# A change to a kernel

A Trainium2 kernel in raw Bass. Each change is traced through the code before it is run; then its result is given, and at the end why.

## The inputs

From the reference program:

~~~python
kernel_name = 'mk_adj_resnorm_d4_adj_r2_6f4469'
~~~

The reference program's inputs, by name, type and shape:

~~~text
x: float32 [8, 1024, 128]
adj: int32 [8, 1024, 1024]
L0_gnn_W: float32 [256, 128]
L0_gnn_b: float32 [128]
L1_gnn_W: float32 [128, 128]
L1_gnn_b: float32 [128]
L1_gnn_a: float32 [256]
L2_gnn_W: float32 [128, 128]
L2_gnn_a: float32 [256, 1]
L3_gnn_att_W: float32 [128, 128]
L3_gnn_W0: float32 [128, 128]
L3_gnn_b0: float32 [128]
L3_gnn_W1: float32 [128, 128]
L3_gnn_b1: float32 [128]
~~~

## The kernel

This version passes the check below. Parts that the changes do not touch are left out, as marked.

~~~python
import concourse.bass as bass
from concourse import mybir
from contextlib import ExitStack
F32 = mybir.dt.float32
BF16 = mybir.dt.bfloat16
I32 = mybir.dt.int32
U32 = mybir.dt.uint32
U8 = mybir.dt.uint8
ALU = mybir.AluOpType
ACT = mybir.ActivationFunctionType
AX = mybir.AxisListType
P = 128
# ... lines 13 to 15 left out
GROUP = 4
TOP = 32
# ... lines 18 to 20 left out
class Signal:
    def __init__(self, ctx, nc, name, per, unit=1, ahead=0):
        self.sem = ctx.enter_context(nc.semaphore(name))
        self.per, self.unit, self.ahead = per, unit, ahead
    def at(self, b, k):
        return b * (self.per * self.unit) + (k + self.ahead) * self.unit
    def raised_by(self, instruction):
        return instruction.then_inc(self.sem, self.unit)
class Steps:
    def __init__(self, eng):
        self.settle = eng.drain
    def done(self, instruction):
# ... lines 33 to 45 stand in the diff
    B, N, C = x.shape
    T = N // P
    PAIRS = T // 2
    G = N // GROUP
    GP = P // GROUP
    LOOPED = B - 2
# ... lines 52 to 56 left out
    with ExitStack() as ctx:
# ... lines 58 to 61 left out
        def signal(name, per, unit=1, ahead=0):
            return Signal(ctx, nc, name, per, unit, ahead)
        ident = sb("ident", [P, P])
        ident_bf = sb("ident_bf", [P, P], BF16)
        ones = sb("ones", [P, P])
        pack_w = sb("pack_w", [P, GP], BF16)
        group_key = sb("group_key", [P, G])
        w0_sb = sb("w0_sb", [P, 2, P])
        b0_row = sb("b0_row", [1, P])
# ... lines 71 to 82 left out
        adj_bf = sb("adj_bf", [P, 2, N], BF16)
        adj_u8 = [sb(f"adj_u8{i}", [P, T, N], U8) for i in range(2)]
        adj_t = [sb(f"adj_t{i}", [P, T, N], BF16) for i in range(2)]
# ... lines 86 to 89 left out
        keys = sb("keys", [P, 2, G])
# ... lines 91 to 94 left out
        members = sb("members", [P, 2, GROUP, TOP])
# ... lines 96 to 99 left out
        rows = sb("rows", [P, T, SAMPLES], U32)
        gathered = sb("gathered", [P, RING, SAMPLES * C])
        pooled = sb("pooled", [P, T, C])
        xs = [sb(f"xs{i}", [P, T, C]) for i in range(2)]
        xt = sb("xt", [P, N])
# ... lines 105 to 110 left out
        pooled_t = probs_t[:, 0, :]
# ... lines 112 to 115 left out
        head = xt[:, :].rearrange("p (t c) -> p t c", t=T)
# ... lines 117 to 139 left out
        turn = ps("turn", [P, T, P], BF16)
# ... lines 141 to 143 left out
        low, high = big[:, 0:N], big[:, N:2 * N]
        low_t = low.rearrange("p (t c) -> p t c", t=T)
        high_t = high.rearrange("p (t c) -> p t c", t=T)
        heads = big[:, :].rearrange("p (t c) -> p t c", t=T)
        side_t = side[:, :].rearrange("p (t c) -> p t c", t=T)
        halves = [slice(0, 512), slice(512, 1024)]
# ... lines 150 to 156 left out
        out_stored = signal("out_stored", 1, 16, ahead=1)
        adj_converted = signal("adj_converted", T)
        adj_narrowed = signal("adj_narrowed", T)
        adj_turned = signal("adj_turned", T)
        adj_t_ready = signal("adj_t_ready", T)
        packed_ready = signal("packed_ready", PAIRS)
        packed_read = signal("packed_read", PAIRS)
        rows_ready = signal("rows_ready", PAIRS)
# ... lines 165 to 175 stand in the diff
        x_normed = signal("x_normed", 4, ahead=1)
        x_normed2 = signal("x_normed2", 4)
        cols_psum = signal("cols_psum", 2)
# ... lines 179 to 206 left out
        att_tanh = signal("att_tanh", 2 * T, ahead=1)
# ... lines 208 to 211 left out
        loads = [(w0_sb[:, :, :], w0.rearrange("(h p) o -> p h o", p=P)),
                 (b0_row[:, :], b0.rearrange("(a c) -> a c", a=1)),
# ... lines 214 to 223 left out
        def _(sp):
            def load_adj(b, t):
                if not (isinstance(b, int) and b == 0 and t < 2):
                    sp.wait_ge(adj_narrowed.sem, adj_narrowed.at(b, t - 1))
                adj_loaded[t % 2].raised_by(sp.dma_start(adj_in[:, t % 2, :], adj_tiles[b, t]))
            def load_x(b, slot):
                if not (isinstance(b, int) and b < 2):
                    sp.wait_ge(out_stored.sem, out_stored.at(b - 1, 0))
                sp.dma_start(xs[slot][:, :, :], x_tiles[b]).then_inc(x_loaded[slot].sem, 16)
# ... lines 233 to 242 stand in the diff
            sp.sem_inc(out_stored.sem, out_stored.unit)
            for t in range(2):
                load_adj(0, t)
            for dst, src in loads:
                with nc.allow_non_contiguous_dma(reason="small weights"):
# ... lines 248 to 256 stand in the diff
            for b in range(LOOPED, B):
                graph(b, b % 2, False)
            sp.wait_ge(out_stored.sem, out_stored.at(B, 0))
        @block.gpsimd
        def _(pool):
            nc.gpsimd.memset(ident[:, :], 0.0).then_inc(consts, 1)
            nc.gpsimd.memset(pack_w[:, :], 0.0).then_inc(consts, 1)
            nc.gpsimd.memset(ones[:, :], 1.0).then_inc(consts, 1)
# ... lines 265 to 267 left out
            nc.gpsimd.affine_select(out=ident[:, :], in_=ident[:, :], compare_op=ALU.not_equal, fill=1.0,
# ... lines 269 to 276 left out
            def gather(b, t):
                if t % 2 == 0:
                    pool.wait_ge(rows_ready.sem, rows_ready.at(b, t // 2 + 1))
                if not (isinstance(b, int) and b == 0 and t < RING):
                    pool.wait_ge(rows_pooled.sem, rows_pooled.at(b, t - RING + 1))
                pool.sem_inc(gathers_begun, 1)
                for k in range(SAMPLES):
                    rows_gathered[t % RING].raised_by(pool.indirect_dma_start(
                        out=gathered[:, t % RING, k * C:(k + 1) * C], out_offset=None, in_=x_rows,
                        in_offset=bass.IndirectOffsetOnAxis(ap=rows[:, t, k:k + 1], axis=0),
                        bounds_check=B * N - 1, oob_is_err=False))
            for t in range(T):
                gather(0, t)
            with pool.Fori(1, B) as b:
                for t in range(T):
# ... lines 292 to 298 stand in the diff
                    act.wait_ge(adj_loaded[t % 2].sem, adj_loaded[t % 2].at(b, t // 2 + 1))
                    adj_converted.raised_by(nc.scalar.activation(
# ... lines 301 to 309 stand in the diff
                act.wait_ge(x_turned.sem, x_turned.at(b, layer + 1))
                xt_ready.raised_by(nc.scalar.activation(xt[:, :], low, ACT.Copy, accum_out=x_sum[:, 0:1]))
            def norm_half(b, slot, layer):
                act.wait_ge(norm_scale.sem, norm_scale.at(b, layer + 1))
                for t in range(T // 2, T):
                    if layer == 3 and t == T - 1:
                        act.wait_ge(x_normed.sem, x_normed.at(b, 4))
# ... lines 317 to 323 stand in the diff
                sum_ready.raised_by(nc.scalar.copy(value_sum[:, 0:C], side[0:1, 512:512 + C]))
                act.wait_ge(shifts_ready.sem, shifts_ready.at(b, layer))
                act.wait_ge(row_psum.sem, row_psum.at(b, layer))
                nc.scalar.activation(col_gain[:, :], col_gap[:, :], ACT.Exp, scale=NEG_SLOPE - 1.0,
                                     bias=col_shift[:, 0:1])
                row_gain_ready.raised_by(nc.scalar.activation(row_gain[:, :], low, ACT.Exp, scale=1.0 - NEG_SLOPE,
                                                              bias=row_shift[:, 0:1]))
                value_gain_ready.raised_by(nc.scalar.activation(
                    values[:, :, C:C + 1].rearrange("p t a -> p (t a)"), col_gap[:, :], ACT.Exp))
                act.wait_ge(value_gain_ready.sem, value_gain_ready.at(b, layer))
                act.wait_ge(z_psum.sem, z_psum.at(b, layer))
                for t in range(T):
# ... lines 336 to 342 stand in the diff
                    nc.scalar.activation(relu_part[:, t, :], heads[:, t, 0:C], ACT.Relu, scale=recip[:, t:t + 1])
                    last = nc.scalar.activation(exp_part[:, t, :], heads[:, t, 0:C], ACT.Exp,
# ... lines 345 to 367 stand in the diff
                act.wait_ge(xw_psum.sem, xw_psum.at(b, 1))
                xw_ready.raised_by(nc.scalar.copy(values[:, :, 0:C], low_t))
                for t in range(T + 2):
                    if t < T:
                        act.wait_ge(row_max.sem, row_max.at(b, t + 1))
                        if t >= 3:
                            act.wait_ge(att_turned.sem, att_turned.at(b, t - 2))
                        att_exp.raised_by(nc.scalar.activation(work[:, t % 3, :], (low, high)[t % 2], ACT.Exp,
                                                               bias=neg_max[:, t:t + 1]))
# ... lines 377 to 387 stand in the diff
                                                                scale=recip[:, t:t + 1]))
                    if step == 0:
                        act.wait_ge(y_turned.sem, y_turned.at(b, 1))
# ... lines 391 to 399 stand in the diff
            act.wait_ge(setup_psum, 1)
            for l in range(2):
                nc.scalar.copy(gat_wt[l][:, :], side[:, l * P:(l + 1) * P])
            nc.scalar.copy(score_bias[:, 0:1], side[:, 256:257])
            nc.scalar.mul(neg_score_bias[:, 0:1], side[:, 256:257], -1.0)
            nc.scalar.mul(score_bias[:, 1:2], side[:, 256:257], 0.0)
            nc.scalar.mul(neg_score_bias[:, 1:2], side[:, 256:257], 0.0).then_inc(setup_done, 1)
            act.wait_ge(setup_psum, 2)
            for l in range(2):
# ... lines 409 to 417 stand in the diff
            for b in range(LOOPED, B):
                graph(b, b % 2, False)
        @block.tensor
        def _(pe):
            def transposes(dst, src):
# ... lines 423 to 437 stand in the diff
                    pe.wait_ge(adj_t_ready.sem, adj_t_ready.at(b, t + 1))
                    for j in range(T):
                        last = nc.tensor.matmul(packed[:, t % 2, j * GP:(j + 1) * GP],
# ... lines 441 to 446 stand in the diff
                                            stop=bias_row is None)
                    if bias_row is not None:
                        last = nc.tensor.matmul(dst[:, t, :], ones[0:1, :], bias_row, start=False, stop=True)
                return last
            def turn_x(b, slot, layer):
                x_turned.raised_by(transposes(low, xs[slot]))
                pe.wait_ge(xt_ready.sem, xt_ready.at(b, layer + 1))
# ... lines 454 to 460 stand in the diff
                for t in range(T):
                    last = nc.tensor.matmul(side[:, 2 * t:2 * t + 2], xt[:, t * P:(t + 1) * P],
                                            gat_srow[l][:, :, 0], start=True, stop=True)
                cols_psum.raised_by(last)
                w = gat_wt[0] if l == 0 else gat_w[1]
                last = nc.tensor.matmul(side[0:1, 512:512 + C], x_sum[:, 0:1], w[:, :], start=True, stop=(l == 1))
                if l == 0:
                    last = nc.tensor.matmul(side[0:1, 512:512 + C], n_nodes[:, :], b1_row[:, :], start=False,
                                            stop=True)
                sum_psum.raised_by(last)
                for half in halves:
                    last = nc.tensor.matmul(low[:, half], gat_srow[l][:, 0, :], xt[:, half], start=True, stop=True)
                row_psum.raised_by(last)
                pe.wait_ge(lanes_ready.sem, lanes_ready.at(b, layer))
                pe.wait_ge(sum_ready.sem, sum_ready.at(b, layer))
                lanes_turned.raised_by(nc.tensor.transpose(side[0:2, 512:512 + P], lane_top[:, :], ident[:, :]))
                project(high_t, w[:, :], b1_row[:, :] if l == 0 else None, range(T // 2))
                pe.wait_ge(tops_ready.sem, tops_ready.at(b, layer))
                tops_spread.raised_by(nc.tensor.matmul(side[:, 1020:1022], ones[0:2, :], both_diag[:, :],
                                                       start=True, stop=True))
                z_psum.raised_by(project(high_t, w[:, :], b1_row[:, :] if l == 0 else None, range(T // 2, T)))
                pe.wait_ge(row_gain_ready.sem, row_gain_ready.at(b, layer))
                pe.wait_ge(z_ready.sem, z_ready.at(b, layer))
                for t in range(T):
                    nc.tensor.matmul(heads[:, t, 0:C + 1], iso_row[:, t * P:(t + 1) * P], value_sum[:, :],
                                     start=(t % 2 == 0), stop=False, skip_group_check=True)
                for j in range(T):
                    pe.wait_ge(gat_probs.sem, gat_probs.at(b, l * T + j + 1))
                    for t in range(T):
                        last = nc.tensor.matmul(heads[:, t, 0:C + 1], probs_t[:, j, t * P:(t + 1) * P],
                                                values[:, j, :], start=False, stop=(j == T - 1),
# ... lines 492 to 503 stand in the diff
                x_turned.raised_by(transposes(low, xs[slot]))
                pe.wait_ge(rows_ready.sem, rows_ready.at(b, PAIRS))
                for t in range(T):
# ... lines 507 to 528 stand in the diff
                    last = nc.tensor.matmul(high[:, half], watt_sb[:, :], xt[:, half], start=True, stop=True)
                q_psum.raised_by(last)
                xw_psum.raised_by(project(low_t, w3_sb[0][:, :], b3_row[0][:, :]))
                pe.wait_ge(q_ready.sem, q_ready.at(b, 1))
                pe.wait_ge(xw_ready.sem, xw_ready.at(b, 1))
                for t in range(T + 2):
                    if t < T:
                        if t >= 2:
                            pe.wait_ge(att_exp.sem, att_exp.at(b, t - 1))
                        for half in halves:
                            last = nc.tensor.matmul((low, high)[t % 2][:, half], queries[:, t * P:(t + 1) * P],
                                                    xt[:, half], start=True, stop=True)
                        logits_psum.raised_by(last)
                    if t >= 2:
                        pe.wait_ge(att_masked.sem, att_masked.at(b, t - 1))
                        if t >= 3:
                            pe.wait_ge(att_t_ready.sem, att_t_ready.at(b, t - 2))
                        for m in range(T):
# ... lines 547 to 556 stand in the diff
                        if t % 4 == 3:
                            att_heads.raised_by(last)
                    if step == 0:
                        pe.wait_ge(att_tanh.sem, att_tanh.at(b, T))
                        y_turned.raised_by(transposes(high, head))
# ... lines 562 to 569 stand in the diff
            for l in range(2):
                nc.tensor.transpose(side[:, l * P:(l + 1) * P], gat_w[l][:, :], ident[:, :])
# ... lines 572 to 576 left out
            for l in range(2):
                w = gat_w[0] if l == 0 else gat_wt[1]
                for h in range(2):
                    last = nc.tensor.matmul(high[:, (2 * l + h) * P:(2 * l + h + 1) * P], w[:, :],
# ... lines 581 to 589 stand in the diff
            for b in range(LOOPED, B):
                graph(b, b % 2, False)
        @block.vector
        def _(dve):
            steps = Steps(dve)
            done, settle, link = steps.done, steps.settle, steps.link
            def bc(ap, shape):
                return ap.to_broadcast(shape)
            def top_32(dst, src):
                for k in range(0, TOP, 8):
# ... lines 600 to 602 left out
                                                         in_values=src[i], imm_value=0.0))
                        settle()
# ... lines 605 to 611 stand in the diff
                nc.vector.tensor_scalar(connected[slot][:, two], degree[slot][:, two], 0.0, None, ALU.is_gt)
                nc.vector.tensor_scalar(pool_floor[slot][:, two], degree[slot][:, two], float(SAMPLES), LOWEST,
                                        ALU.is_gt, ALU.mult)
                for i in range(2):
                    done(nc.vector.scalar_tensor_tensor(out=keys[:, i, :], in0=packed[:, i, :], scalar=0.0,
                                                        in1=group_key[:, :], op0=ALU.is_gt, op1=ALU.mult))
                settle()
# ... lines 619 to 624 stand in the diff
                for bit in range(GROUP):
                    done(nc.vector.tensor_scalar(top_bit[:, bit, :, :], top_int[:, :, :], bit, 1,
                                                 ALU.logical_shift_right, ALU.bitwise_and))
                settle()
                for bit in range(GROUP):
                    done(nc.vector.scalar_tensor_tensor(out=members[:, :, bit, :], in0=top_base[:, :, :],
                                                        scalar=float(bit), in1=top_bit[:, bit, :, :],
                                                        op0=ALU.subtract, op1=ALU.mult))
                settle()
                top_32(top_members, [members[:, i, :, :].rearrange("p g k -> p (g k)") for i in range(2)])
                first = top_members[:, :, 0:SAMPLES]
                link(nc.vector.scalar_tensor_tensor(out=missing[:, :, :], in0=first, scalar=0.0,
                                                    in1=bc(top_members[:, :, 0:1], [P, 2, SAMPLES]),
                                                    op0=ALU.is_equal, op1=ALU.mult))
                link(nc.vector.tensor_tensor(row_f[:, :, :], missing[:, :, :], first, ALU.add))
                link(nc.vector.tensor_scalar(row_f[:, :, :], row_f[:, :, :], -1.0, float(N), ALU.mult, ALU.add))
                rows_ready.raised_by(nc.vector.tensor_scalar(rows[:, two, :], row_f[:, :, :], float(N - 1),
                                                             row_base[:, 0:1], ALU.min, ALU.add))
                if pair == PAIRS - 1:
                    dve.wait_ge(rows_ready.sem, rows_ready.at(b, PAIRS))
                    link(nc.vector.tensor_scalar(row_base[:, :], row_base[:, :], float(N), None, ALU.add))
            def pool_tile(b, slot, t):
                ring = rows_gathered[t % RING]
                dve.wait_ge(ring.sem, ring.at(b, (t // RING + 1) * SAMPLES))
                if t == 0 and not (isinstance(b, int) and b == 0):
                    dve.wait_ge(pooled_turned.sem, pooled_turned.at(b, 0))
                link(nc.vector.tensor_reduce(
                    pooled[:, t, :], gathered[:, t % RING, :].rearrange("p (k c) -> p c k", k=SAMPLES), AX.X, ALU.max))
# ... lines 653 to 658 stand in the diff
                settle()
                for t in range(T):
                    done(nc.vector.bn_aggr(moments[:, t, :], stats[:, t, :]))
                settle()
                link(nc.vector.tensor_scalar(spread[:, :], moments[:, :, 1], EPS, None, ALU.add))
                link(nc.vector.tensor_scalar(guess[:, :], spread[:, :].bitcast(I32), 1, None,
                                             ALU.logical_shift_right))
                link(nc.vector.tensor_scalar(rstd[:, :].bitcast(I32), guess[:, :], -1.0, RSQRT_GUESS,
                                             ALU.mult, ALU.add))
                for _ in range(3):
                    link(nc.vector.tensor_tensor(error[:, :], rstd[:, :], rstd[:, :], ALU.mult))
                    link(nc.vector.scalar_tensor_tensor(out=error[:, :], in0=error[:, :], scalar=-0.5,
                                                        in1=spread[:, :], op0=ALU.mult, op1=ALU.mult))
                    link(nc.vector.scalar_tensor_tensor(out=rstd[:, :], in0=error[:, :], scalar=1.5,
                                                        in1=rstd[:, :], op0=ALU.add, op1=ALU.mult))
                norm_scale.raised_by(nc.vector.scalar_tensor_tensor(
                    out=offset[:, :], in0=moments[:, :, 0], scalar=-1.0, in1=rstd[:, :],
                    op0=ALU.mult, op1=ALU.mult))
                for t in range(T // 2):
# ... lines 678 to 684 stand in the diff
                lanes_ready.raised_by(nc.vector.tensor_reduce(lane_top[:, :], cols, AX.X, ALU.max))
                dve.wait_ge(lanes_turned.sem, lanes_turned.at(b, layer))
                link(nc.vector.tensor_reduce(both_top[:, :], side[0:2, 512:512 + P], AX.X, ALU.max))
                tops_ready.raised_by(nc.vector.tensor_scalar(both_diag[:, :], ident[0:2, 0:2], both_top[:, 0:1],
                                                             None, ALU.mult))
                dve.wait_ge(tops_spread.sem, tops_spread.at(b, layer))
                link(nc.vector.tensor_scalar(neg_top[:, :], side[:, 1021:1022], -1.0, neg_score_bias[:, l:l + 1],
                                             ALU.mult, ALU.add))
                done(nc.vector.tensor_scalar(col_gap[:, :], cols[:, 1, :], score_bias[:, l:l + 1], neg_top[:, 0:1],
                                             ALU.add, ALU.add))
                link(nc.vector.tensor_scalar(crest[:, :], side[:, 1020:1021], neg_top[:, 0:1], 0.0,
                                             ALU.subtract, ALU.max))
                nc.vector.tensor_scalar(row_shift[:, :], crest[:, :], neg_top[:, 0:1], NEG_SLOPE - 1.0,
                                        ALU.add, ALU.mult)
                shifts_ready.raised_by(nc.vector.tensor_scalar(col_shift[:, :], crest[:, :], NEG_SLOPE - 1.0, None,
                                                               ALU.mult))
                dve.wait_ge(row_gain_ready.sem, row_gain_ready.at(b, layer))
                for j in range(T):
# ... lines 703 to 709 stand in the diff
                for h in range(2):
                    tiles = slice(4 * h, 4 * h + 4)
                    dve.wait_ge(elu_ready.sem, elu_ready.at(b, 2 * l + h + 1))
                    link(nc.vector.scalar_tensor_tensor(out=xs[slot][:, tiles, :], in0=relu_part[:, tiles, :],
                                                        scalar=-1.0, in1=xs[slot][:, tiles, :],
                                                        op0=ALU.add, op1=ALU.add))
                    link(nc.vector.scalar_tensor_tensor(out=xs[slot][:, tiles, :], in0=exp_part[:, tiles, :],
                                                        scalar=1.0, in1=xs[slot][:, tiles, :],
# ... lines 718 to 737 stand in the diff
                        row_max.raised_by(nc.vector.tensor_reduce(neg_max[:, t:t + 1], (low, high)[t % 2], AX.X,
                                                                  ALU.max, negate=True))
                    if t >= 1:
                        dve.wait_ge(att_exp.sem, att_exp.at(b, t))
                        att_masked.raised_by(nc.vector.scalar_tensor_tensor(
                            out=work[:, (t - 1) % 3, :], in0=adj_u8[slot][:, t - 1, :],
                            scalar=isolated[slot][:, t - 1:t], in1=work[:, (t - 1) % 3, :],
                            op0=ALU.add, op1=ALU.mult, accum_out=row_sum[:, t - 1:t]))
# ... lines 746 to 757 stand in the diff
                    nc.vector.tensor_copy(gat_arep[l][:, h, :], bc(gat_a[l][:, h:h + 1], [P, P]))
            nc.vector.tensor_copy(b1_rep, bc(b1_col[:, 0:1], [P, P])).then_inc(reps_ready, 1)
            x_normed.raised_by(nc.vector.memset(row_base[:, :], 0.0))
# ... lines 761 to 770 stand in the diff
                graph(two * 2 + 1, 1, True)
            for b in range(LOOPED, B):
# ... lines 773 to 775 left out
def kernel(**inputs):
# ... lines 777 to 782 left out
    for name in _INS:
        a = _np.ascontiguousarray(inputs[name])
        arrays[f"in_{name}_dram"] = a
        args.append(nc.dram_tensor(f"in_{name}_dram", a.shape, _mybir.dt.from_np(a.dtype), kind="ExternalInput").ap())
    out = nc.dram_tensor("out_0_dram", inputs["x"].shape, _mybir.dt.float32, kind="ExternalOutput").ap()
# ... lines 788 to 790 left out
~~~

## The check

Each version is built for the chip and then run in the instruction-level simulator with its race detector on. The run must end, and the outputs must be finite and agree with the reference within bounds. A version can fail by a data race, a semaphore race, a deadlock, NaN or inf, wrong values, a read of memory that it has not written, or a refusal by the build. The simulator fills memory that was never written with NaN and refuses most reads of bytes that still belong to an earlier tile. The race detector takes semaphore waits and drains, with what follows from them, as order. Queue order serves between TensorE's matmuls and transposes, except in the row-tile case below; on another engine it does not order a compute instruction's write after an earlier compute instruction's read, whatever the distance. It also counts as data races, when nothing orders them, two engines on one PSUM bank and 32-partition quadrant, reads included; two matmuls from different row tiles of one tiling mode into one bank and quadrant; and two Pool instructions in which different Q7 cores both read or both write the same 16 partitions, the cores being counted from each operand's start partition. A wait on an engine's compute instruction covers its earlier compute instructions. Most reads of SBUF or PSUM bytes last written under another tensor's name are refused, padding included.

## Change 1, to the kernel above

~~~diff
--- before.py
+++ after.py
@@ -33,13 +33,15 @@
         pass
     def link(self, instruction):
         self.settle()
-FEED = {1: [(1, 1)], 3: [(1, 2)], 5: [(1, 3)], 8: [(2, 0)]}
-SIDE = {2: [("search", 1, 1), ("pool", 1, 0)],
-        4: [("search", 1, 2), ("pool", 1, 1)],
-        5: [("pool", 1, 2)],
-        6: [("search", 1, 3), ("pool", 1, 3)],
-        7: [("pool", 1, 4)],
-        8: [("pool", 1, 5), ("search", 2, 0), ("pool", 1, 6), ("pool", 1, 7)]}
+FEED = {0: (1, 2), 1: (1, 3), 2: (2, 0), 3: (2, 1)}
+SIDE = {"layer 0": [("keys", 1, 1), ("members", 1, 1)],
+        "gat 1": [("keys", 1, 2)],
+        "gat 1 heads": [("pool", 1, 0), ("members", 1, 2)],
+        "gat 2": [("keys", 1, 3), ("pool", 1, 1)],
+        "gat 2 heads": [("members", 1, 3), ("pool", 1, 2)],
+        "attention": [("pool", 1, 3), ("pool", 1, 4)],
+        "steps": [("keys", 2, 0), ("members", 2, 0), ("pool", 1, 5)],
+        "end": [("pool", 1, 6), ("pool", 1, 7)]}
 def exists(b, ahead, graphs, in_loop):
     return in_loop or b + ahead < graphs
 def build_graph_layers(nc, x, adj, w0, b0, w1, b1, a1, w2, a2, watt, w3a, b3a, w3b, b3b, out):
@@ -165,11 +167,11 @@
         rows_gathered = [signal(f"rows_gathered{i}", T // RING * SAMPLES, 16) for i in range(RING)]
         gathers_begun = ctx.enter_context(nc.semaphore("gathers_begun"))
         rows_pooled = signal("rows_pooled", T)
-        pooled_turned = signal("pooled_turned", 1)
-        pooled_t_ready = signal("pooled_t_ready", 1)
+        pooled_turned = signal("pooled_turned", 2)
+        pooled_t_ready = signal("pooled_t_ready", 2)
         x_turned = signal("x_turned", 4)
         xt_ready = signal("xt_ready", 4)
-        sage_psum = signal("sage_psum", 1)
+        sage_psum = signal("sage_psum", 2)
         iso_turned = signal("iso_turned", 1)
         iso_ready = signal("iso_ready", 1)
         norm_scale = signal("norm_scale", 4)
@@ -233,10 +235,10 @@
             def graph(b, slot, in_loop):
                 if exists(b, 1, B, in_loop):
                     load_x(b + 1, 1 - slot)
-                    for t in range(2, T):
+                    for t in range(6, T):
                         load_adj(b + 1, t)
                 if exists(b, 2, B, in_loop):
-                    for t in range(2):
+                    for t in range(6):
                         load_adj(b + 2, t)
                 sp.wait_ge(x_normed2.sem, x_normed2.at(b, 4))
                 out_stored.raised_by(sp.dma_start(out_tiles[b], xs[slot][:, :, :]))
@@ -248,9 +250,9 @@
                     sp.dma_start(dst, src).then_inc(weights, 16)
             for t in range(2, T):
                 load_adj(0, t)
-            for t in range(2):
+            load_x(0, 0)
+            for t in range(6):
                 load_adj(1, t)
-            load_x(0, 0)
             with sp.Fori(0, LOOPED // 2) as two:
                 graph(two * 2, 0, True)
                 graph(two * 2 + 1, 1, True)
@@ -292,7 +294,7 @@
                     gather(b, t)
         @block.scalar
         def _(act):
-            def feed(b, slot, pair, reused):
+            def convert(b, slot, pair, reused=False):
                 if pair == 0 and reused:
                     act.wait_ge(att_masked.sem, att_masked.at(b - 2, T))
                 for t in (2 * pair, 2 * pair + 1):
@@ -301,9 +303,17 @@
                         adj_bf[:, t % 2, :], adj_in[:, t % 2, :], ACT.Copy,
                         accum_out=degree[slot][:, t:t + 1]))
                     adj_narrowed.raised_by(nc.scalar.copy(adj_u8[slot][:, t, :], adj_in[:, t % 2, :]))
-                for t in (2 * pair, 2 * pair + 1):
-                    act.wait_ge(adj_turned.sem, adj_turned.at(b, t + 1))
-                    adj_t_ready.raised_by(nc.scalar.copy(adj_t[slot][:, :, t * P:(t + 1) * P], turn[:, :, :]))
+            def take_turned(b, slot, t):
+                act.wait_ge(adj_turned.sem, adj_turned.at(b, t + 1))
+                adj_t_ready.raised_by(nc.scalar.copy(adj_t[slot][:, :, t * P:(t + 1) * P], turn[:, :, :]))
+            def feed(b, slot, layer, part, in_loop):
+                ahead, pair = FEED[layer]
+                if exists(b, ahead, B, in_loop):
+                    if part == 0:
+                        convert(b + ahead, (slot + ahead) % 2, pair, ahead == 2)
+                    else:
+                        for t in (2 * pair, 2 * pair + 1):
+                            take_turned(b + ahead, (slot + ahead) % 2, t)
             def take_xt(b, layer):
                 if layer == 0 and not (isinstance(b, int) and b == 0):
                     act.wait_ge(x_normed.sem, x_normed.at(b, 0))
@@ -317,7 +327,7 @@
                     last = nc.scalar.activation(xs[slot][:, t, :], xs[slot][:, t, :], ACT.Identity,
                                                 scale=rstd[:, t:t + 1], bias=offset[:, t:t + 1])
                 x_normed2.raised_by(last)
-            def gat(b, slot, layer, between):
+            def gat(b, slot, layer, in_loop):
                 l = layer - 1
                 take_xt(b, layer)
                 act.wait_ge(sum_psum.sem, sum_psum.at(b, layer))
@@ -336,7 +346,8 @@
                     last = nc.scalar.activation(values[:, t, 0:C], high_t[:, t, :], ACT.Copy,
                                                 scale=values[:, t, C:C + 1])
                 z_ready.raised_by(last)
-                between()
+                if layer == 1:
+                    feed(b, slot, layer, 0, in_loop)
                 for t in range(T):
                     if t % 2 == 0:
                         act.wait_ge(gat_recip.sem, gat_recip.at(b, (l * T + t) // 2 + 1))
@@ -345,23 +356,21 @@
                                                 scale=recip[:, t:t + 1])
                     if t % 4 == 3:
                         elu_ready.raised_by(last)
+                if layer == 1:
+                    feed(b, slot, layer, 1, in_loop)
                 norm_half(b, slot, layer)
             def graph(b, slot, in_loop):
-                def point(n):
-                    for ahead, pair in FEED.get(n, []):
-                        if exists(b, ahead, B, in_loop):
-                            feed(b + ahead, (slot + ahead) % 2, pair, ahead == 2)
                 take_xt(b, 0)
-                act.wait_ge(pooled_turned.sem, pooled_turned.at(b, 1))
-                pooled_t_ready.raised_by(nc.scalar.copy(pooled_t, high))
                 act.wait_ge(iso_turned.sem, iso_turned.at(b, 1))
                 iso_ready.raised_by(nc.scalar.copy(iso_row[:, :], side[0:1, :]))
+                for h in range(2):
+                    act.wait_ge(pooled_turned.sem, pooled_turned.at(b, h + 1))
+                    pooled_t_ready.raised_by(nc.scalar.copy(pooled_t[:, halves[h]], high[:, halves[h]]))
+                feed(b, slot, 0, 0, in_loop)
+                feed(b, slot, 0, 1, in_loop)
                 norm_half(b, slot, 0)
-                point(1)
-                gat(b, slot, 1, lambda: point(2))
-                point(3)
-                gat(b, slot, 2, lambda: point(4))
-                point(5)
+                gat(b, slot, 1, in_loop)
+                gat(b, slot, 2, in_loop)
                 take_xt(b, 3)
                 act.wait_ge(q_psum.sem, q_psum.at(b, 1))
                 q_ready.raised_by(nc.scalar.mul(queries[:, :], high, float(C) ** -0.5))
@@ -377,11 +386,13 @@
                     if t >= 2:
                         act.wait_ge(att_turned.sem, att_turned.at(b, t - 1))
                         att_t_ready.raised_by(nc.scalar.copy(probs_t[:, :, (t - 2) * P:(t - 1) * P], side_t))
-                point(6)
+                feed(b, slot, 2, 0, in_loop)
                 act.wait_ge(recip_ready.sem, recip_ready.at(b, 1))
                 for step in range(2):
                     src = (low_t, high_t)[step]
                     for t in range(T):
+                        if step == 0 and t % 4 == 0 and exists(b, 2, B, in_loop):
+                            take_turned(b + 2, slot, 2 * FEED[2][1] + t // 4)
                         if t % 4 == 0:
                             act.wait_ge(att_heads.sem, att_heads.at(b, 2 * step + t // 4 + 1))
                         att_tanh.raised_by(nc.scalar.activation(head[:, t, :], src[:, t, :], ACT.Tanh,
@@ -391,9 +402,9 @@
                         y_ready.raised_by(nc.scalar.copy(xt[:, :], high))
                         act.wait_ge(xw_psum.sem, xw_psum.at(b, 2))
                         xw_ready.raised_by(nc.scalar.copy(values[:, :, 0:C], low_t))
-                        point(7)
+                        feed(b, slot, 3, 0, in_loop)
+                feed(b, slot, 3, 1, in_loop)
                 norm_half(b, slot, 3)
-                point(8)
             act.wait_ge(consts, N_CONST)
             att_tanh.raised_by(nc.scalar.copy(ident_bf[:, :], ident[:, :]))
             nc.scalar.copy(group_key[:, :], group_key_i).then_inc(setup_done, 1)
@@ -409,9 +420,10 @@
                 last = nc.scalar.copy(gat_srow[l][:, :, :], high[:, l * 2 * P:(l + 1) * 2 * P].rearrange(
                     "p (h c) -> p h c", h=2))
             last.then_inc(setup_done, 1)
-            for pair in range(PAIRS):
-                feed(0, 0, pair, False)
-            feed(1, 1, 0, False)
+            for b, pair in [(0, pair) for pair in range(PAIRS)] + [(1, 0), (1, 1)]:
+                convert(b, b, pair)
+                for t in (2 * pair, 2 * pair + 1):
+                    take_turned(b, b, t)
             with act.Fori(0, LOOPED // 2) as two:
                 graph(two * 2, 0, True)
                 graph(two * 2 + 1, 1, True)
@@ -423,15 +435,14 @@
                 for t in range(T):
                     last = nc.tensor.transpose(dst[:, t * P:(t + 1) * P], src[:, t, :], ident[:, :])
                 return last
-            def feed(b, slot, pair):
-                for t in (2 * pair, 2 * pair + 1):
-                    pe.wait_ge(adj_converted.sem, adj_converted.at(b, t + 1))
-                    if not (isinstance(b, int) and b == 0 and t == 0):
-                        pe.wait_ge(adj_t_ready.sem, adj_t_ready.at(b, t))
-                    for j in range(T):
-                        last = nc.tensor.transpose(turn[:, j, :], adj_bf[:, t % 2, j * P:(j + 1) * P],
-                                                   ident_bf[:, :])
-                    adj_turned.raised_by(last)
+            def turn_adj(b, slot, t):
+                pe.wait_ge(adj_converted.sem, adj_converted.at(b, t + 1))
+                if not (isinstance(b, int) and b == 0 and t == 0):
+                    pe.wait_ge(adj_t_ready.sem, adj_t_ready.at(b, t))
+                for j in range(T):
+                    last = nc.tensor.transpose(turn[:, j, :], adj_bf[:, t % 2, j * P:(j + 1) * P], ident_bf[:, :])
+                adj_turned.raised_by(last)
+            def pack(b, slot, pair):
                 if not (isinstance(b, int) and b == 0 and pair == 0):
                     pe.wait_ge(packed_read.sem, packed_read.at(b, pair))
                 for t in (2 * pair, 2 * pair + 1):
@@ -441,6 +452,14 @@
                                                 adj_t[slot][:, j, t * P:(t + 1) * P], pack_w[:, :],
                                                 start=True, stop=True)
                 packed_ready.raised_by(last)
+            def feed_pair(b, slot, pair):
+                turn_adj(b, slot, 2 * pair)
+                turn_adj(b, slot, 2 * pair + 1)
+                pack(b, slot, pair)
+            def feed(b, slot, layer, in_loop):
+                ahead, pair = FEED[layer]
+                if exists(b, ahead, B, in_loop):
+                    feed_pair(b + ahead, (slot + ahead) % 2, pair)
             def project(dst, w, bias_row, tiles=range(T)):
                 for t in tiles:
                     last = nc.tensor.matmul(dst[:, t, :], xt[:, t * P:(t + 1) * P], w, start=True,
@@ -454,7 +473,7 @@
             def normed(b, layer):
                 pe.wait_ge(x_normed.sem, x_normed.at(b, layer))
                 pe.wait_ge(x_normed2.sem, x_normed2.at(b, layer))
-            def gat(b, slot, layer, between):
+            def gat(b, slot, layer, in_loop):
                 l = layer - 1
                 normed(b, layer)
                 turn_x(b, slot, layer)
@@ -492,12 +511,9 @@
                                                 skip_group_check=True)
                         if j == T - 1 and t % 2 == 1:
                             gat_heads.raised_by(last)
-                between()
+                if layer == 1:
+                    feed(b, slot, layer, in_loop)
             def graph(b, slot, in_loop):
-                def point(n):
-                    for ahead, pair in FEED.get(n, []):
-                        if exists(b, ahead, B, in_loop):
-                            feed(b + ahead, (slot + ahead) % 2, pair)
                 pe.wait_ge(x_loaded[slot].sem, x_loaded[slot].at(b, 2 - slot))
                 if not (isinstance(b, int) and b == 0):
                     pe.wait_ge(att_tanh.sem, att_tanh.at(b, 0))
@@ -507,22 +523,27 @@
                     last = nc.tensor.transpose(side[0:1, t * P:(t + 1) * P], isolated[slot][:, t:t + 1],
                                                ident[:, :])
                 iso_turned.raised_by(last)
-                pe.wait_ge(rows_pooled.sem, rows_pooled.at(b, T))
-                pooled_turned.raised_by(transposes(high, pooled))
                 pe.wait_ge(xt_ready.sem, xt_ready.at(b, 1))
-                pe.wait_ge(pooled_t_ready.sem, pooled_t_ready.at(b, 1))
-                for t in range(T):
-                    nodes = slice(t * P, (t + 1) * P)
-                    nc.tensor.matmul(low_t[:, t, :], xt[:, nodes], w0_sb[:, 0, :], start=True, stop=False)
-                    nc.tensor.matmul(low_t[:, t, :], pooled_t[:, nodes], w0_sb[:, 1, :], start=False, stop=False)
-                    last = nc.tensor.matmul(low_t[:, t, :], ones[0:1, :], b0_row[:, :], start=False, stop=True)
-                sage_psum.raised_by(last)
-                point(1)
+                for t in range(T):
+                    nc.tensor.matmul(low_t[:, t, :], xt[:, t * P:(t + 1) * P], w0_sb[:, 0, :],
+                                     start=(t % 4 == 0), stop=False, skip_group_check=True)
+                    nc.tensor.matmul(low_t[:, t, :], ones[0:1, :], b0_row[:, :], start=False, stop=False,
+                                     skip_group_check=True)
+                for h in range(2):
+                    tiles = range(4 * h, 4 * h + 4)
+                    pe.wait_ge(rows_pooled.sem, rows_pooled.at(b, 4 * h + 4))
+                    for t in tiles:
+                        last = nc.tensor.transpose(high[:, t * P:(t + 1) * P], pooled[:, t, :], ident[:, :])
+                    pooled_turned.raised_by(last)
+                    pe.wait_ge(pooled_t_ready.sem, pooled_t_ready.at(b, h + 1))
+                    for t in tiles:
+                        last = nc.tensor.matmul(low_t[:, t, :], pooled_t[:, t * P:(t + 1) * P], w0_sb[:, 1, :],
+                                                start=False, stop=True, skip_group_check=True)
+                    sage_psum.raised_by(last)
+                feed(b, slot, 0, in_loop)
                 pe.wait_ge(iso_ready.sem, iso_ready.at(b, 1))
-                gat(b, slot, 1, lambda: point(2))
-                point(3)
-                gat(b, slot, 2, lambda: point(4))
-                point(5)
+                gat(b, slot, 1, in_loop)
+                gat(b, slot, 2, in_loop)
                 normed(b, 3)
                 turn_x(b, slot, 3)
                 for half in halves:
@@ -547,10 +568,16 @@
                             last = nc.tensor.transpose(side_t[:, m, :], work[:, (t - 2) % 3, m * P:(m + 1) * P],
                                                        ident[:, :])
                         att_turned.raised_by(last)
-                point(6)
                 pe.wait_ge(att_t_ready.sem, att_t_ready.at(b, T))
                 for step in range(2):
                     for t in range(T):
+                        if step == 0 and exists(b, 2, B, in_loop):
+                            if t == 3:
+                                turn_adj(b + 2, slot, 2 * FEED[2][1])
+                            if t == 5:
+                                turn_adj(b + 2, slot, 2 * FEED[2][1] + 1)
+                            if t == 7:
+                                pack(b + 2, slot, FEED[2][1])
                         for m in range(T):
                             last = nc.tensor.matmul((low_t, high_t)[step][:, t, :], probs_t[:, m, t * P:(t + 1) * P],
                                                     values[:, m, 0:C], start=(m == 0), stop=(m == T - 1))
@@ -562,8 +589,7 @@
                         pe.wait_ge(y_ready.sem, y_ready.at(b, 1))
                         xw_psum.raised_by(project(low_t, w3_sb[1][:, :], b3_row[1][:, :]))
                         pe.wait_ge(xw_ready.sem, xw_ready.at(b, 2))
-                        point(7)
-                point(8)
+                feed(b, slot, 3, in_loop)
             pe.wait_ge(weights, WEIGHTS_IN)
             pe.wait_ge(consts, N_CONST)
             pe.wait_ge(reps_ready, 1)
@@ -581,9 +607,8 @@
                                             gat_arep[l][:, h, :], start=True, stop=True)
             last.then_inc(setup_psum, 1)
             pe.wait_ge(setup_done, 3)
-            for pair in range(PAIRS):
-                feed(0, 0, pair)
-            feed(1, 1, 0)
+            for b, pair in [(0, pair) for pair in range(PAIRS)] + [(1, 0), (1, 1)]:
+                feed_pair(b, b, pair)
             with pe.Fori(0, LOOPED // 2) as two:
                 graph(two * 2, 0, True)
                 graph(two * 2 + 1, 1, True)
@@ -605,7 +630,7 @@
                     for i in range(2):
                         done(nc.vector.max(dst[:, i, k:k + 8], src[i]))
                     settle()
-            def search(b, slot, pair):
+            def find_keys(b, slot, pair):
                 two = slice(2 * pair, 2 * pair + 2)
                 dve.wait_ge(packed_ready.sem, packed_ready.at(b, pair + 1))
                 nc.vector.tensor_scalar(isolated[slot][:, two], degree[slot][:, two], 0.0, None, ALU.is_equal)
@@ -619,6 +644,8 @@
                 packed_read.raised_by(nc.vector.tensor_tensor(keys[:, :, :], keys[:, :, :], packed[:, :, :], ALU.add))
                 settle()
                 top_32(top_keys, [keys[:, i, :] for i in range(2)])
+            def find_members(b, slot, pair):
+                two = slice(2 * pair, 2 * pair + 2)
                 link(nc.vector.tensor_copy(top_int[:, :, :], top_keys[:, :, :]))
                 done(nc.vector.tensor_scalar(top_base[:, :, :], top_int[:, :, :], GROUP, 2,
                                              ALU.logical_shift_right, ALU.logical_shift_left))
@@ -653,6 +680,11 @@
                 rows_pooled.raised_by(nc.vector.tensor_scalar(
                     pooled[:, t, :], pooled[:, t, :], connected[slot][:, t:t + 1], pool_floor[slot][:, t:t + 1],
                     ALU.mult, ALU.max))
+            def side_work(b, slot, place, in_loop):
+                stages = {"keys": find_keys, "members": find_members, "pool": pool_tile}
+                for stage, ahead, i in SIDE[place]:
+                    if exists(b, ahead, B, in_loop):
+                        stages[stage](b + ahead, (slot + ahead) % 2, i)
             def layer_norm(slot):
                 for t in range(T):
                     done(nc.vector.bn_stats(stats[:, t, :], xs[slot][:, t, :]))
@@ -678,7 +710,8 @@
                     last = nc.vector.tensor_scalar(xs[slot][:, t, :], xs[slot][:, t, :], moments[:, t, 0:1],
                                                    rstd[:, t:t + 1], ALU.subtract, ALU.mult)
                 x_normed.raised_by(last)
-            def gat(b, slot, layer, between):
+            def gat(b, slot, layer, in_loop):
+                side_work(b, slot, f"gat {layer}", in_loop)
                 l = layer - 1
                 dve.wait_ge(cols_psum.sem, cols_psum.at(b, layer))
                 cols = side[:, 0:2 * T].rearrange("p (t h) -> p h t", h=2)
@@ -703,7 +736,7 @@
                     gat_probs.raised_by(nc.vector.scalar_tensor_tensor(
                         out=probs_t[:, j, :], in0=row_gain[:, :], scalar=col_gain[:, j:j + 1],
                         in1=adj_t[slot][:, j, :], op0=ALU.max, op1=ALU.mult))
-                between()
+                side_work(b, slot, f"gat {layer} heads", in_loop)
                 for t in range(0, T, 2):
                     dve.wait_ge(gat_heads.sem, gat_heads.at(b, (l * T + t) // 2 + 1))
                     gat_recip.raised_by(nc.vector.reciprocal(recip[:, t:t + 2], heads[:, t:t + 2, C]))
@@ -718,20 +751,16 @@
                                                         op0=ALU.min, op1=ALU.add))
                 layer_norm(slot)
             def graph(b, slot, in_loop):
-                def point(n):
-                    for kind, ahead, i in SIDE.get(n, []):
-                        if exists(b, ahead, B, in_loop):
-                            (search if kind == "search" else pool_tile)(b + ahead, (slot + ahead) % 2, i)
                 flat = xs[slot][:, :, :].rearrange("p t c -> p (t c)")
-                dve.wait_ge(sage_psum.sem, sage_psum.at(b, 1))
-                link(nc.vector.scalar_tensor_tensor(out=flat, in0=low, scalar=0.0, in1=flat,
-                                                    op0=ALU.max, op1=ALU.add))
+                side_work(b, slot, "layer 0", in_loop)
+                for h in range(2):
+                    dve.wait_ge(sage_psum.sem, sage_psum.at(b, h + 1))
+                    link(nc.vector.scalar_tensor_tensor(out=flat[:, halves[h]], in0=low[:, halves[h]], scalar=0.0,
+                                                        in1=flat[:, halves[h]], op0=ALU.max, op1=ALU.add))
                 layer_norm(slot)
-                point(1)
-                gat(b, slot, 1, lambda: point(2))
-                point(3)
-                gat(b, slot, 2, lambda: point(4))
-                point(5)
+                gat(b, slot, 1, in_loop)
+                gat(b, slot, 2, in_loop)
+                side_work(b, slot, "attention", in_loop)
                 for t in range(T + 1):
                     if t < T:
                         dve.wait_ge(logits_psum.sem, logits_psum.at(b, t + 1))
@@ -746,12 +775,11 @@
                         settle()
                 dve.wait_ge(att_masked.sem, att_masked.at(b, T))
                 recip_ready.raised_by(nc.vector.reciprocal(recip[:, :], row_sum[:, :]))
-                point(6)
-                point(7)
+                side_work(b, slot, "steps", in_loop)
                 dve.wait_ge(att_tanh.sem, att_tanh.at(b, 2 * T))
                 link(nc.vector.tensor_tensor(flat, flat, head[:, :, :].rearrange("p t c -> p (t c)"), ALU.add))
                 layer_norm(slot)
-                point(8)
+                side_work(b, slot, "end", in_loop)
             dve.wait_ge(weights, WEIGHTS_IN)
             for l in range(2):
                 for h in range(2):
@@ -761,10 +789,12 @@
             settle()
             dve.wait_ge(setup_done, 3)
             for pair in range(PAIRS):
-                search(0, 0, pair)
+                find_keys(0, 0, pair)
+                find_members(0, 0, pair)
             for t in range(T):
-                if t == T - 2:
-                    search(1, 1, 0)
+                if t == 4:
+                    find_keys(1, 1, 0)
+                    find_members(1, 1, 0)
                 pool_tile(0, 0, t)
             with dve.Fori(0, LOOPED // 2) as two:
                 graph(two * 2, 0, True)
~~~

### Trace

1. Hunks in order.
- FEED/SIDE: feed by layer (pairs 2, 3 of b+1; 0, 1 of b+2); side work keyed by place.
- `pooled_turned`, `pooled_t_ready`, `sage_psum`: per 1 becomes 2.
- SP: adj tiles 6, 7 of b+1 and 0..5 of b+2; setup loads x(0), then adj(1, 0..5).
- ACT `feed` split into `convert` and `take_turned`; touches `adj_bf`, `adj_u8`, `degree`, `adj_t`, `turn`.
- ACT `gat`/`graph`: new feed points; `iso_row` copied first; `pooled_t` copied from `high` in halves.
- ACT and PE setup: adds (1, 1).
- PE `feed` split into `turn_adj` and `pack`; layer 0 accumulation regrouped in `low_t`; b+2 turns and pack placed inside step 0.
- DVE `search` split into `find_keys` and `find_members`; `low` read in halves; setup search at t == 4.

2. Counts. `halves` end at 1024, so N = 1024, T = 8, PAIRS = 4. Order on ACT and PE: setup (0, 0..3), (1,0), (1,1); graph b gives (b+1,2), (b+1,3), (b+2,0), (b+2,1). Each graph gets four pairs in order, so `adj_converted`, `adj_turned`, `adj_t_ready` and `packed_ready` stay monotone. DVE keys: (b+1,1), (b+1,2), (b+1,3), (b+2,0), continuing from setup (1,0). `exists` trims the tail alike on SP, ACT, PE and DVE.

3. Accumulation in `low_t`. Four tiles of 128 fp32 fill one 2 KiB bank. `start=(t % 4 == 0)` fires at t = 0 and 4. The Trainium skill, "PSUM — Partial Sum Buffer", states that a first matmul clears the bits of the whole bank, and that later groups on disjoint columns find clear bits and overwrite. Tiles 1..3 overwrite, then the bias and pooled matmuls add. The write over `low` follows `pe.wait_ge(xt_ready.sem, xt_ready.at(b, 1))`. The sums are right.

4. Halves. PE h=0 writes `high` bank 0, waits `pooled_t_ready.at(b, 1)`, writes `low` bank 0 and raises `sage_psum` 2b+1. DVE then reads `low` bank 0 while PE writes `high` bank 1 and `low` bank 1, which are different banks. ACT reads `high[:, halves[h]]` after `pooled_turned.at(b, h + 1)`. `pool_tile` t=0 waits `pooled_turned.at(b, 0)` = 2b, which is both halves of the previous graph. These accesses are ordered.

5. Can PE layer 0 deadlock against `pack`? PE `feed(0)` packs (b+1,2) and waits `packed_read.at(b+1, 2)`, raised by keys (b+1,1). DVE runs those keys at "layer 0", before its `sage_psum` waits, and needs only the pack made at the end of graph b−1. The other packs:
- (b+1,3) needs keys (b+1,2), at "gat 1".
- (b+2,0) needs keys (b+1,3), at "gat 2".
- (b+2,1) needs keys (b+2,0), at "steps", ahead of DVE's `att_tanh` wait.

Each key stage precedes the pack that needs it.

6. Does ACT step 0 deadlock with PE? ACT order: `take_turned`(tile 0), `att_heads` 1, tanh 0..3, `take_turned`(tile 1), `att_heads` 2. PE order: turn 0 at t=3, heads 1, turn 1 at t=5 (needs take 0), pack at t=7 (needs take 1). Take 1 depends only on heads 1 and turn 1, both issued earlier. No cycle forms.

7. SP. Setup load (1,5) waits `adj_narrowed.at(1, 4)`, met by setup convert (1,1). In graph b, loads (b+1, 6..7) need pair 2, converted in layer 0. The last load (b+2,5) needs `adj_narrowed.at(b+2, 4)`, raised by `feed(b, slot, 3, 0)` in step 0 of graph b, before the store's `x_normed2` wait. `load_x(b+1)` follows the store of b−1 on the queue. All waits are reachable.

8. Is `adj_bf` overwritten before PE has read it? Each `convert` must follow a `take_turned` wait on both earlier turns. Graph order on ACT: convert(b+1,2), takes; convert(b+1,3), takes; convert(b+2,0), takes in step 0 at t = 0 and 4; convert(b+2,1) after step 0, takes. The `adj_turned` wait closes each one.

9. Slot reuse for b+2, which is now written during graph b. `convert(b+2, 0)` waits `att_masked.at(b, T)`, covering DVE's reads of `adj_u8[slot]` and, as earlier DVE instructions, of `adj_t[slot]` in `gat` and of `degree`. Takes and convert (b+2,1) follow that wait on ACT. `find_keys(b+2, 0)` writes `isolated[slot][:, 0:2]` after `dve.wait_ge(att_masked.sem, att_masked.at(b, T))`. PE's `isolated` transposes precede `sage_psum`, which DVE waited on. `connected` and `pool_floor` were last read by pool(b) in graph b−1, with drains since.

10. Is `rows` overwritten under a gather? `find_members(b+2, 0)` writes `rows[:, 0:2]` at "steps". Pool (b+1,0) and (b+1,1) waited on those gathers earlier. Members (b+1,1) writes rows 2:4 after pool (b,7). Setup members (1,0) at t == 4 follows pool (0, 0..3). Pool (b+1,0) sits before members (b+1,2) but needs only pair 0. RING is not printed; gather t needs pool t−RING, which always precedes pool t. `row_base` advances after pair 3, before (b+2,0). `top_keys` is not rewritten between keys and members on the printed lines.

11. `pe.wait_ge(rows_ready.sem, rows_ready.at(b, PAIRS))` is met at "gat 2 heads" of b−1.

12. Which earlier readers guard the new early PE writes of `high` in layer 0? ACT's step 1 tanh of b−1 reads `high_t`, and PE waits `att_tanh.at(b, 0)` at the top of the graph, which with ahead=1 is 16b+1, the last tanh. `pooled_t` aliases `probs_t[:, 0, :]`, read by PE in step 1. ACT's `pooled_turned` wait covers those earlier matmuls. DVE's next write of `probs_t` follows `sage_psum` 2b+2.

13. PSUM placement. `big` takes 4 banks, `side` 2, and `turn` 8×128×2 = 2048 B takes 1. `packed` is 2×256×4 = 2048 B if fp32, the last bank; its declaration is left out, as is any aliasing. In `packed`, PE writes follow `packed_read` and DVE reads follow `packed_ready`. In `turn`, PE waits `adj_t_ready.at(b, t)` and ACT waits `adj_turned`. The interleaved turns and packs use banks apart from the open `low_t` groups.

14. `xs[slot]` on DVE. The first half-add follows `sage_psum`, hence PE's `x_loaded` wait and its transposes of `xs`. ACT's `norm_half(0)` follows `norm_scale`. ACT's `convert` in gat 1 needs loads (b+1, 6..7), issued already. Take after `elu_ready` needs PE's turns, issued after `gat_heads` without further DVE dependence.

15. `degree` read by `find_keys` is ordered through `adj_converted`, PE, then `packed_ready`. `degree[(b+1) slot]` pairs 2 and 3 follow the `att_masked` wait made in graph b−1.

16. Weighing. No cycle, count mismatch or unordered access follows from the printed lines. The riskiest new accesses are the writes into `adj_u8[slot]` and `adj_t[slot]` during graph b, closed by `act.wait_ge(att_masked.sem, att_masked.at(b - 2, T))`. The unprinted `packed` placement leaves some doubt. The version is expected to pass.

Verdict before the run: it passes the check (chance of passing: 69 in 100).

### Result

The version passed the check.

## Why change 1 passed

A near version failed with a data race:

~~~text
RaceCondition: Single-core race (core 0)
WRITE(rows) without proper synchronization with prior op READ(rows) that updates rows_gathered0 to 16, but this WRITE only waited on rows_gathered0 >= 0.
Prior Instruction I-319 :  PL DMACopy out=[dt.float32@gathered_set:[[12800, 128], [1, 128]]] in=[dt.float32@in_x_dram_set:[[128, 8192], [1, 128]], dt.uint32@rows_set:[[200, 128], [1, 1]], R[Pool_val_8191_317]] queue=qPoolDynamic mode=Copy oob_is_err=False cce_op=AluOpType.bypass single_packet=False ant_dge_precooked=False  update:S[rows_gathered0]+=16
[cut]
~~~

From that version to this one:

~~~diff
--- before.py
+++ after.py
@@ -789,8 +789,11 @@
             settle()
             dve.wait_ge(setup_done, 3)
-            for b, pair in [(0, pair) for pair in range(PAIRS)] + [(1, 0)]:
-                find_keys(b, b, pair)
-                find_members(b, b, pair)
+            for pair in range(PAIRS):
+                find_keys(0, 0, pair)
+                find_members(0, 0, pair)
             for t in range(T):
+                if t == 4:
+                    find_keys(1, 1, 0)
+                    find_members(1, 1, 0)
                 pool_tile(0, 0, t)
             with dve.Fori(0, LOOPED // 2) as two:
~~~

`rows` has no slot index, so every graph's indices share one buffer. The weakest place is the setup call `find_members(1, 1, 0)`, which writes `rows[:, 0:2, :]`, the entries that graph 0's indirect DMAs for tiles 0 and 1 read as offsets.

The rule for this case comes from the message: VectorE's write after an indirect DMA's read must be ordered after that DMA's completion, in this kernel by a wait on its semaphore. Here the wait is in `pool_tile`: `dve.wait_ge(ring.sem, ring.at(b, (t // RING + 1) * SAMPLES))`. The message's strides give SAMPLES = 200 / 8 = 25 and RING = 12800 / (25 × 128) = 4. Tiles 0 and 1 therefore wait for their ring semaphores to reach 25 × 16 = 400. With `if t == 4:` the write follows both waits on VectorE. The original kernel had the same protection at `t == T - 2`.

The near version ran pair (1, 0) before any `pool_tile`. I-319 is the first gather of tile 0 and raises `rows_gathered0` to 16. The write had waited only for 0. The writer is cut from the message. In the printed code it can only be the `rows_ready.raised_by(...)` write of (1, 0): the gather itself waits for the write of (0, 0), pairs 1 to 3 of graph 0 write other tiles, and the diff moves only the work of (1, 0).

Inside the loop, members (b+2, 0) at "steps" follow pools (b+1, 0) and (b+1, 1). Neither version was run on a chip.

The trace in hindsight. Step 10 decided it: "Setup members (1,0) at t == 4 follows pool (0, 0..3)". It named the order but did not quote the ring wait.

Step 9 says slot b+2 "is now written during graph b". That is new only for pair 1, since the old `FEED` had `8: [(2, 0)]`.

Step 16 ranked `adj_u8` and `adj_t` as riskiest, while the near version broke on `rows`.

Step 13 rested on left-out lines for the dtype and bank of `packed`. The pass settles that the simulator met no conflict there. Step 10 left RING open, and the message gives 4.

To carry over. When the index computation for the next graph is moved earlier and the index buffer has no slot per graph, check that each write is ordered after the completion of every indirect DMA that reads those entries, as here by the wait on its full completion count. Check the setup code as well as the loop.
